# A change to a kernel

A Trainium2 kernel in raw Bass. Each change is traced through the code before it is run; then its result is given, and at the end why.

## The inputs

From the reference program:

~~~python
kernel_name = 'mk_early_fusion_d2_tok_img512_r4_0c64f0'
~~~

The reference program's inputs, by name, type and shape:

~~~text
x: float32 [64, 3, 176, 208]
txt: float32 [64, 128, 128]
L0_tok_W: float32 [128, 768]
L0_tok_b: float32 [128]
L0_tok_cls_token: float32 [1, 1, 128]
L0_tok_pos_emb: float32 [1, 144, 1]
L0_attn_Wq: float32 [128, 128]
L0_attn_bq: float32 [128]
L0_attn_Wk: float32 [128, 128]
L0_attn_bk: float32 [128]
L0_attn_Wv: float32 [128, 128]
L0_attn_bv: float32 [128]
L0_attn_Wo: float32 [128, 128]
L0_attn_bo: float32 [128]
L0_attn_gamma: float32 [128]
L0_attn_beta: float32 [128]
L0_ffn_Wr: float32 [8, 128]
L0_ffn_br: float32 [8]
L0_ffn_W1: float32 [8, 128, 256]
L0_ffn_b1: float32 [8, 256]
L0_ffn_W2: float32 [8, 256, 128]
L0_ffn_b2: float32 [8, 128]
L1_attn_Wq: float32 [128, 128]
L1_attn_Wk: float32 [128, 128]
L1_attn_Wv: float32 [128, 128]
L1_attn_Wg: float32 [128, 8]
L1_attn_Wo: float32 [128, 128]
L1_attn_bo: float32 [128]
L1_ffn_Wg: float32 [128, 16]
L1_ffn_bg: float32 [16]
L1_ffn_We: float32 [16, 128, 128]
L1_ffn_be: float32 [16, 128]
~~~

## The kernel

This version passes the check below. Parts that the changes do not touch are left out, as marked.

~~~python
import concourse.bass as bass
from concourse import mybir
from contextlib import ExitStack
B = 64
D = 128
PATCHES = 143
LX = PATCHES + 1
TXT = 128
L = LX + TXT
KC = 768 // 128
H = 8
DH = D // H
T = L // H
HALF = L // 2
E1 = 8
HID = 256
# ... lines 17 to 19 left out
FW = 3 * FK + D
RT = -(-L // 3)
TILES = ((0, 0), (1, RT), (2, L - RT))
KT = ((0, RT), (RT, RT), (2 * RT, L - 2 * RT))
SUB = 32
# ... lines 25 to 31 stand in the diff
BLOCKS = len(PAIRED) * DH
ROWS = BLOCKS + PARTS
VECS = ("tok_b", "cls", "bq", "bk", "bv", "bo", "gamma", "beta", "bo1") + tuple(f"b1_{i}" for i in range(2 * E1))
NV = len(VECS)
class Chain:
    def __init__(self, eng, s, per_round):
        self.eng, self.s, self.per_round, self.n, self.r = eng, s, per_round, 0, 0
    def start(self, r):
        self.n, self.r = 0, r
    def link(self, ins):
        self.n += 1
        ins.then_inc(self.s, 1)
        self.eng.wait_ge(self.s, self.r * self.per_round + self.n)
    def end(self):
# ... lines 46 to 51 stand in the diff
    ALU = mybir.AluOpType
# ... lines 53 to 55 left out
    with ctx:
        def sb(name, shape, dt=f32):
            return ctx.enter_context(nc.sbuf_tensor(name, shape, dt))
        def sem(name):
            return ctx.enter_context(nc.semaphore(name))
# ... lines 61 to 64 left out
        wr_s = sb("wr_s", [128, E1])
        br_s = sb("br_s", [128, E1])
        w1_s = sb("w1_s", [128, E1, HID])
        w2_s = sb("w2_s", [128, E1, 2, D])
        b2_s = sb("b2_s", [E1, D])
        wp_s = sb("wp_s", [128, 3 * D + H])
        ident_s = sb("ident_s", [128, 128])
        tri_s = sb("tri_s", [128, E1, E1])
        erow_s = sb("erow_s", [E1, E1, 128])
# ... lines 74 to 81 left out
        xb = sb("xb", [128, KC, PATCHES])
# ... lines 83 to 88 stand in the diff
        diag = sb("diag", [RT, 2, 3, RT])
# ... lines 90 to 102 left out
        den = sb("den", [128, L])
# ... lines 104 to 111 stand in the diff
        cmp1 = sb("cmp1", [RT, 3, E1, E1])
# ... lines 113 to 119 stand in the diff
        x3 = sb("x3", [128, L])
# ... lines 121 to 126 left out
        P = ctx.enter_context(nc.psum_tensor("P1", [128, 8, 512], f32))
# ... lines 128 to 131 left out
        consts_set = sem("consts_set")
# ... lines 133 to 138 stand in the diff
        k_mm = sem("k_mm")
        v_mm = sem("v_mm")
        q_out = sem("q_out")
        k_out = sem("k_out")
        v_out = sem("v_out")
# ... lines 144 to 158 left out
        ctx_out = sem("ctx_out")
# ... lines 160 to 165 stand in the diff
        z2_ready = sem("z2_ready")
        h1_ready = sem("h1_ready")
# ... lines 168 to 172 left out
        combT_ready = sem("combT_ready")
        up_mm = sem("up_mm")
        gelu_done = sem("gelu_done")
        bc_mm = sem("bc_mm")
        hs_ready = sem("hs_ready")
        down_mm = sem("down_mm")
        h2_ready = sem("h2_ready")
        h2_stored = sem("h2_stored")
        proj_mm = sem("proj_mm")
        proj_out = sem("proj_out")
        feat_ready = sem("feat_ready")
# ... lines 184 to 186 left out
        class Norm:
            def __init__(self, name, half):
# ... lines 189 to 196 left out
                self.bc_mm = sem(name + "_bc_mm")
                self.ready = sem(name + "_ready")
        ln1, lny, ln2, ln3 = Norm("ln1", 0), Norm("lny", 1), Norm("ln2", 1), Norm("ln3", 0)
        loads = [(tokw_s, tok_w), (vec_s, vecs), (wqkv_s, wqkv), (wo_s, wo), (wr_s, wr), (br_s, br), (w1_s, w1),
                 (w2_s, w2), (b2_s, b2), (wp_s, wp), (ident_s, ident), (tri_s, tri), (erow_s, expert_rows),
                 (pos_s, pos)]
# ... lines 203 to 229 stand in the diff
                                 qkvT[j * DH:(j + 1) * DH, 2, :].rearrange("d (h t) -> d h t", h=H)).then_inc(v_stored, 16)
                sp.wait_ge(parts_ready, b + 1)
                for j in range(H):
# ... lines 233 to 238 stand in the diff
                for a, dst in ((0, qs), (1, ks)):
                    for n, pair in enumerate(PAIRED):
# ... lines 241 to 283 stand in the diff
        @block.tensor
        def _(pe):
            mm = nc.tensor.matmul
            def mean(n, src):
                mm(P[:, 6, 0:L], mean_w[:, :], src, start=True, stop=True).then_inc(n.mean_mm, 1)
            def variance(n, b):
                pe.wait_ge(n.squared, b + 1)
                for t, s in TILES:
                    last = mm(P[0:RT, 7, t:t + 1], sq[:, n.half, s:s + RT], mean_w[:, 0:1], start=True, stop=True)
                last.then_inc(n.var_mm, 1)
            def spread(n, b):
                pe.wait_ge(n.diag_ready, b + 1)
                for t, s in TILES:
# ... lines 297 to 349 stand in the diff
                    mean(lny, y1[:, :])
                elif k == 3:
# ... lines 352 to 374 stand in the diff
                        last = mm(P[0:nk, a, t * HALF:(t + 1) * HALF], qs[0:BLOCKS, h, k0:k0 + nk],
# ... lines 376 to 386 left out
            def values(b, h):
                pe.wait_ge(probs, b * H + h + 1)
                if h:
                    pe.wait_ge(ctx_out, b * H + h)
                for t, (k0, nk) in enumerate(KT):
# ... lines 392 to 402 stand in the diff
                pe.wait_ge(hs_ready, b * E1 + e + 1)
                for k in range(2):
                    last = mm(P[:, 5, 0:L], w2_s[:, e, k, :], hs[:, e % 2, k, :],
                              start=False, stop=(e == E1 - 1 and k == 1))
                last.then_inc(down_mm, 1)
            def maxima(b, h):
# ... lines 409 to 411 left out
                for t, (k0, nk) in enumerate(KT):
                    last = mm(P[0:PARTS, 5, k0:k0 + nk], nparts[0:nk, h % 2, t, :], ident_h[0:nk, 0:nk],
                              start=True, stop=True)
# ... lines 415 to 427 stand in the diff
                                c = (h * 3 + t) * (DH + 1)
# ... lines 429 to 433 left out
                    for h in range(H):
                        if heads and h + 1 < H:
# ... lines 436 to 474 stand in the diff
        @block.scalar
        def _(act):
            A = nc.scalar.activation
            def squares(n, b):
                act.wait_ge(n.centred, b + 1)
                A(sq[:, n.half, :], xc[:, n.half, :], ACT.Square).then_inc(n.squared, 1)
# ... lines 481 to 497 stand in the diff
                act.wait_ge(proj_mm, b * 3 + t + 1)
                src = P[0:RT, 6 + t % 2, :]
                kq = src[:, 0:2 * D].rearrange("p (a h d) -> p a h d", a=2, h=H)
                A(relu[:, t, :, :, 0:DH], kq, ACT.Relu)
                A(relu[:, t, :, :, DH:PHI], kq, ACT.Relu, scale=-1.0)
# ... lines 503 to 520 stand in the diff
                    deviation(lny, b)
# ... lines 522 to 537 stand in the diff
                    act.wait_ge(ctx_stored, b * 16)
                A(ctxu[:, :, h * T:(h + 1) * T], P[0:DH + 1, 4, 0:L].rearrange("p (j t) -> p j t", j=H),
                  ACT.Copy).then_inc(ctx_out, 1)
            def row(b, h):
                act.wait_ge(max_tr, b * H + h + 1)
                A(qs[BLOCKS:ROWS, h, :], P[0:PARTS, 5, 0:L], ACT.Copy).then_inc(max_row, 1)
            def gelu(b, e):
                act.wait_ge(up_mm, b * E1 + e + 1)
                if e >= 2:
                    act.wait_ge(hs_ready, b * E1 + e - 1)
                for k in range(2):
                    A(gl[:, e % 2, k, :], P[:, 2 * (e % 2) + k, 0:L], ACT.Gelu,
# ... lines 550 to 564 stand in the diff
                            act.wait_ge(st_mm, i * H + h + 1)
# ... lines 566 to 589 stand in the diff
            V = nc.vector
            mid = Chain(dve, router_step, ROUTER_STEPS)
            mem = Chain(dve, feature_step, FEATURE_STEPS)
            tops = Chain(dve, max_step, MAX_STEPS * H)
            split = Chain(dve, part_step, PART_STEPS)
            def centre(n, src, b):
                dve.wait_ge(n.mean_mm, b + 1)
                V.tensor_tensor(xc[:, n.half, :], src, P[:, 6, 0:L], ALU.subtract).then_inc(n.centred, 1)
            def invert(n, b):
                dve.wait_ge(n.sd_ready, b + 1)
                V.reciprocal(rstd[:, n.half, :], sd[:, n.half, :]).then_inc(n.rstd_ready, 1)
# ... lines 601 to 604 left out
            def scaled(n, dst, b):
# ... lines 606 to 623 stand in the diff
                    if known(b, 1):
                        dve.wait_ge(parts_ready, b)
# ... lines 626 to 643 stand in the diff
                g = bta[:, :, :].unsqueeze(3)
                if k == 1:
                    mem.start(b)
                    dve.wait_ge(proj_out, (b + 1) * 3)
                    mem.link(V.tensor_tensor(prod[:, :, :, 0:1], r[:, :, :, 0:1], r[:, :, :, PHI - 1:PHI], ALU.mult))
                elif k in (2, 4):
                    q = slice((k // 2 - 1) * H, k // 2 * H)
                    mem.link(V.tensor_tensor(prod[:, :, q, 1:PHI], r[:, :, q, 1:PHI], r[:, :, q, 0:PHI - 1], ALU.mult))
                elif k in (5, 6):
                    q = slice((k - 5) * H, (k - 4) * H)
                    mem.link(V.tensor_reduce(fsum[:, :, q], prod[:, :, q, :], AX.X, ALU.add))
                elif k == 7:
                    mem.link(V.tensor_scalar(fsum[:, :, :], fsum[:, :, :], 1e-6, None, ALU.add))
                    mem.link(V.reciprocal(fsum[:, :, :], fsum[:, :, :]))
                    mem.link(V.tensor_scalar(bta[:, :, :], bta[:, :, :], 0.5, 0.5, ALU.mult, ALU.add))
                    if known(b, 1):
                        dve.wait_ge(feat_stored, b * 48)
                elif k == 8:
                    for a in range(2):
                        c = 2 * FK * a
                        f = V.tensor_tensor(feat[:, :, c:c + FK].rearrange("p t (h f) -> p t h f", h=H),
                                            prod[:, :, a * H:(a + 1) * H, :],
                                            fsum[:, :, a * H:(a + 1) * H].unsqueeze(3).to_broadcast([RT, 3, H, PHI]),
                                            ALU.mult)
                        mem.link(f)
                elif k == 9:
                    mem.link(V.tensor_tensor(feat[:, :, FK:2 * FK].rearrange("p t (h f) -> p t h f", h=H),
                                             feat[:, :, 0:FK].rearrange("p t (h f) -> p t h f", h=H),
                                             g.to_broadcast([RT, 3, H, PHI]), ALU.mult))
                elif k == 10:
# ... lines 674 to 684 stand in the diff
                    dve.wait_ge(wo_mm, b + 1)
                    V.scalar_tensor_tensor(y1[:, :], P[:, 6, 0:L], vec("bo"), xn1[:, p, :], ALU.add, ALU.add)\
                     .then_inc(y1_ready, 1)
                elif k == 2:
                    dve.wait_ge(y1_ready, b + 1)
                    centre(lny, y1[:, :], b)
                elif k == 4:
                    invert(lny, b)
                elif k == 5:
# ... lines 694 to 715 stand in the diff
                    mid.link(V.tensor_tensor(ex[:, :, :], ex[:, :, :], r8[:, :].unsqueeze(2).to_broadcast([RT, 3, E1]),
# ... lines 717 to 719 left out
                    mid.link(V.tensor_tensor(cmp1[:, :, :, :], other, mine, ALU.is_gt))
                    mid.link(V.tensor_tensor(cmp2[:, :, :, :], other, mine, ALU.is_equal))
# ... lines 722 to 728 left out
            def maximum(b, h):
# ... lines 730 to 737 left out
                tops.link(V.tensor_copy(part[0], nmx[:, :]))
                tops.link(V.tensor_tensor(nleft[:, :], nmx[:, :], part[0], ALU.subtract))
                tops.link(V.tensor_copy(part[1], nleft[:, :]))
                tops.link(V.tensor_tensor(part[2], nleft[:, :], part[1], ALU.subtract))
                if h == H - 1:
# ... lines 743 to 750 stand in the diff
                        V.tensor_copy(vaug[:, :, :, :], P[0:RT, 5, 0:H * 3 * (DH + 1)].rearrange(
                            "p (h t d) -> p h t d", h=H, t=3)).then_inc(vaug_ready, 1)
                    for h in range(H):
# ... lines 754 to 782 stand in the diff
            V.memset(ks[BLOCKS:ROWS, :, :], 1.0).then_inc(consts_set, 1)
# ... lines 784 to 788 left out
            V.tensor_scalar(pos_s[:, 1:LX], pos_s[:, 1:LX], vec("tok_b"), None, ALU.add).then_inc(pos_ready, 1)
            V.tensor_scalar(h0[:, :, 0:1], pos_s[:, 0:1].unsqueeze(1).to_broadcast([128, 2, 1]), vec("cls"), None,
# ... lines 791 to 797 stand in the diff
    f32 = mybir.dt.float32
    ALU = mybir.AluOpType
    ACT = mybir.ActivationFunctionType
    NSUB = -(-L // SUB)
    LAST = (L - SUB) // 2
    ctx = ExitStack()
    with ctx:
        def sb(name, shape, dt=f32):
            return ctx.enter_context(nc.sbuf_tensor(name, shape, dt))
        def sem(name):
            return ctx.enter_context(nc.semaphore(name))
# ... lines 809 to 823 left out
        P = ctx.enter_context(nc.psum_tensor("P2", [128, 8, 512], f32))
# ... lines 825 to 856 left out
        def _(sp):
            def at(b):
                return b if isinstance(b, int) else sp.snap(b)
            def sub(n, p0):
                quads = [at(p0 + 4 * c) for c in range(QUADS)]
                for c in range(QUADS):
                    if c >= 2 or known(n, 1):
                        sp.wait_ge(kqt_ready, n * PAIRS + 4 * (c - 1))
                    for k in range(2):
                        sp.dma_start(kin[B * k:B * k + B, c % 2, :, :],
                                     feat_v[k][:, bass.ds(quads[c], 4), 0:3 * FK]).then_inc(k_loaded[c % 2], 16)
                if known(n, 1):
                    sp.wait_ge(r2_ready, n * QUADS)
                for k in range(2):
                    sp.dma_start(vin[B * k:B * k + B, :, :],
                                 feat_v[k][:, bass.ds(quads[0], PAIRS), 3 * FK:FW]).then_inc(v_loaded, 16)
# ... lines 873 to 885 left out
        def _(pe):
            mm = nc.tensor.matmul
# ... lines 888 to 1006 left out
        def _(act):
            A = nc.scalar.activation
            def sub(n):
# ... lines 1010 to 1024 left out
                for i in range(0, 2 * NT, 2):
                    act.wait_ge(low_tr, n * 2 * NT + i + 1)
                    A(low[:, 4 * (i // 2):4 * (i // 2) + 4, 0:3:2, :],
                      P[:, 4 + i % 4, :].rearrange("p (t k s) -> p t k s", t=4, k=2)[:, :, :, 0:SUB],
                      ACT.Copy, scale=-1.0).then_inc(low_even, 1)
                for i in range(0, NT, 2):
                    act.wait_ge(inv_tr, n * NT + i + 1)
                    A(invT[:, :, 4 * i:4 * i + 4].rearrange("p q t -> p t q"),
                      P[:, 4 + i % 4, :].rearrange("p (t q) -> p t q", t=4), ACT.Copy).then_inc(invT_even, 1)
                def take_u1(c):
                    act.wait_ge(u1_mm, n * QUADS + c + 1)
                    A(u1[:, c % 2, :, :].rearrange("p a n -> p (a n)"), P[:, c % 2, :], ACT.Copy).then_inc(u1_ready, 1)
                def take_u2(c):
                    act.wait_ge(u2_mm, n * QUADS + c + 1)
                    A(u2[:, c % 2, :, :].rearrange("p a n -> p (a n)"), P[:, c % 2, :], ACT.Copy).then_inc(u2_ready, 1)
# ... lines 1040 to 1049 left out
        def _(dve):
            V = nc.vector
            chain = Chain(dve, solve_step, SOLVE_STEPS)
            def sub(n):
# ... lines 1054 to 1070 left out
                for s in range(SUB - 1):
# ... lines 1072 to 1075 left out
                    ins = V.tensor_tensor(inv[:, below, :, 0:s + 1], inv[:, below, :, 0:s + 1],
# ... lines 1077 to 1106 left out
def experts_out(nc, read_d, h2_d, vecs, wo1, wg, bg, we, be, ident, expert_numbers, out):
# ... lines 1108 to 1114 left out
    with ctx:
        def sb(name, shape, dt=f32):
            return ctx.enter_context(nc.sbuf_tensor(name, shape, dt))
        def sem(name):
            return ctx.enter_context(nc.semaphore(name))
# ... lines 1120 to 1131 left out
        h2 = sb("h2b", [128, GRP, L])
# ... lines 1133 to 1152 left out
        P = ctx.enter_context(nc.psum_tensor("P3", [128, 8, 512], f32))
# ... lines 1154 to 1187 left out
        def _(sp):
            def at(b):
                return b if isinstance(b, int) else sp.snap(b)
# ... lines 1191 to 1195 left out
            def load_h2(first):
                sp.dma_start(h2[:, :, :], h2_d[bass.ds(first, GRP)].rearrange("o p n -> p o n")).then_inc(h2_in, 16)
# ... lines 1198 to 1216 left out
        def _(pe):
            mm = nc.tensor.matmul
            def group(r):
# ... lines 1220 to 1226 left out
                for u in range(GRP):
                    pe.wait_ge(rf_ready, r * GRP + u + 1)
                    mm(P[:, 2 * u, 0:L], wo1_s[:, :], rf[:, u, :], start=True, stop=True).then_inc(wo1_mm, 1)
                for u in range(GRP):
                    pe.wait_ge(h3_ready, r * GRP + u + 1)
                    mm(P[:, 2 * u, 0:L], mean3[:, :], h3[:, u, :], start=True, stop=True).then_inc(mean_mm, 1)
# ... lines 1233 to 1247 left out
                mm(P[:, 3, 0:GRP], ones3[0:1, :], gate[:, :], start=True, stop=True).then_inc(gate_mm, 1)
                for u in range(GRP):
                    pe.wait_ge(wsel_ready, r * GRP + u + 1)
                    mm(P[:, 2 * u, 0:L], wsel[:, u, :], x4[:, u, :], start=True, stop=True).then_inc(y_mm, 1)
# ... lines 1252 to 1257 left out
        def _(act):
            A = nc.scalar.activation
            def group(r):
                for u in range(GRP):
                    act.wait_ge(read_tr, r * GRP + u + 1)
                    A(rf[:, u, :], P[:, 2 * u, 0:L], ACT.Copy).then_inc(rf_ready, 1)
                for u in range(GRP):
                    act.wait_ge(centred, r * GRP + u + 1)
                    A(sq[:, u, :], xc[:, u, :], ACT.Square).then_inc(squared, 1)
                for u in range(GRP):
                    act.wait_ge(var_mm, r * GRP + u + 1)
                    A(sd[:, u, :], P[0:RT, 2 * u + 1, 0:3], ACT.Sqrt, bias=eps3[0:RT, :]).then_inc(sd_ready, 1)
                act.wait_ge(sc_ready, r + 1)
                A(sc[:, :, :], sc[:, :, :], ACT.Exp).then_inc(sc_exp, 1)
                act.wait_ge(gate_mm, r + 1)
                A(gcol[:, :], P[:, 3, 0:GRP], ACT.Copy).then_inc(gcol_ready, 1)
                for u in range(GRP):
                    e = act.value_load(best[0:1, u:u + 1], min_val=0, max_val=E2 - 1)
                    act.wait_ge(gcol_ready, r + 1)
                    A(wsel[:, u, :], we_s[:, bass.ds(e * D, D)], ACT.Copy, scale=gcol[:, u:u + 1]).then_inc(wsel_ready, 1)
                    A(bsel[:, u:u + 1], be_s[:, bass.ds(e, 1)], ACT.Copy, scale=gcol[:, u:u + 1]).then_inc(bsel_ready, 1)
# ... lines 1279 to 1284 left out
        def _(dve):
            V = nc.vector
            chain = Chain(dve, gate_step, GATE_STEPS)
            def group(r):
# ... lines 1289 to 1298 left out
                for u in range(GRP):
                    dve.wait_ge(sd_ready, r * GRP + u + 1)
                    V.reciprocal(rstd[:, u, :], sd[:, u, :]).then_inc(rstd_ready, 1)
# ... lines 1302 to 1309 left out
                V.tensor_reduce(msum[:, :], x4[:, :, :], AX.X, ALU.add).then_inc(msum_ready, GRP)
# ... lines 1311 to 1337 left out
            V.memset(mean3[:, :], 1.0 / D).then_inc(consts3_set, 1)
# ... lines 1339 to 1400 left out
~~~

## The check

Each version is built for the chip and then run in the instruction-level simulator with its race detector on. The run must end, and the outputs must be finite and agree with the reference within bounds. A version can fail by a data race, a semaphore race, a deadlock, NaN or inf, wrong values, a read of memory that it has not written, or a refusal by the build. The simulator fills memory that was never written with NaN and refuses most reads of bytes that still belong to an earlier tile.

## Change 1, to the kernel above

~~~diff
--- before.py
+++ after.py
@@ -25,7 +25,7 @@
 PAIRS = 16
 QUADS = PAIRS // 4
 GRP = 4
-ROUTER_STEPS, FEATURE_STEPS, SOLVE_STEPS, GATE_STEPS = 11, 11, 2 * (SUB - 1), 10
+ROUTER_STEPS, FEATURE_STEPS, SOLVE_STEPS, GATE_STEPS = 10, 11, 2 * (SUB - 1), 10
 MAX_STEPS, PART_STEPS = 5, 3
 PARTS = 3
 PAIRED = ((0, 0), (0, 1), (0, 2), (1, 0), (1, 1), (2, 0))
@@ -46,6 +46,8 @@
         assert self.n == self.per_round, (self.n, self.per_round)
 def known(b, least):
     return not isinstance(b, int) or b >= least
+def there(b):
+    return not isinstance(b, int) or 0 <= b < B
 def images(nc, x, txt, tok_w, pos, vecs, wqkv, wo, wr, br, w1, w2, b2, wp, ident, tri, expert_rows, h2_d, feat_d):
     f32 = mybir.dt.float32
     bf16 = mybir.dt.bfloat16
@@ -83,6 +85,7 @@
         h0 = sb("h0", [128, 2, L])
         xn1 = sb("xn1", [128, 2, L])
         xc = sb("xc", [128, 2, L])
+        text = sb("text", [128, TXT])
         sq = sb("sq", [128, 2, L])
         sd = sb("sd", [RT, 2, 3])
         rstd = sb("rstd", [RT, 2, 3])
@@ -104,8 +107,8 @@
         y1 = sb("y1", [128, L])
         z1 = sb("z1", [128, L])
         z2 = sb("z2", [128, L])
-        h1 = sb("h1", [128, L])
-        x2 = sb("x2", [128, L])
+        h1 = sb("h1", [128, 2, L])
+        x2 = sb("x2", [128, 2, L])
         lg = sb("lg", [RT, 3, E1])
         ex = sb("ex", [RT, 3, E1])
         r8 = sb("r8", [RT, 3])
@@ -113,7 +116,7 @@
         cmp2 = sb("cmp2", [RT, 3, E1, E1])
         rank = sb("rank", [RT, 3, E1])
         comb = sb("comb", [RT, 3, E1])
-        combT = sb("combT", [E1, L])
+        combT = sb("combT", [E1, 2, L])
         gl = sb("gl", [128, 2, 2, L])
         hs = sb("hs", [128, 2, 2, L])
         h2 = sb("h2", [128, L])
@@ -133,6 +136,7 @@
         pos_ready = sem("pos_ready")
         x_in = sem("x_in")
         txt_in = sem("txt_in")
+        text_ready = sem("text_ready")
         tok_mm = sem("tok_mm")
         h0_ready = sem("h0_ready")
         q_mm = sem("q_mm")
@@ -160,6 +164,7 @@
         ctx_stored = sem("ctx_stored")
         cfm_in = sem("cfm_in")
         den_in = sem("den_in")
+        den_ready = sem("den_ready")
         cfm_ready = sem("cfm_ready")
         wo_mm = sem("wo_mm")
         y1_ready = sem("y1_ready")
@@ -203,27 +208,22 @@
         NSET = 8
         block = ctx.enter_context(nc.Block())
         def schedule(round_):
-            round_(0, 0, with_features=False, tail=False, experts=False, project=False)
-            round_(1, 1, with_features=False, project=False)
-            round_(2, 0, with_features=False)
-            round_(3, 1)
-            round_(4, 0)
+            for i in range(5):
+                round_(i, i % 2)
             with round_.eng.Fori(5, B - 2, 2) as i:
                 round_(i, 1)
                 round_(i + 1, 0)
-            round_(B - 1, 1, start=False)
-            round_(B, 0, heads=False, start=False)
-            round_(B + 1, 1, heads=False, start=False, tail=False, experts=False)
-            round_(B + 2, 0, heads=False, start=False, tail=False, experts=False, project=False)
+            for i in range(B - 1, B + 4):
+                round_(i, i % 2)
         @block.sync
         def _(sp):
             def at(b):
                 return b if isinstance(b, int) else sp.snap(b)
             def load_x(b):
                 sp.dma_start(xb[:, :, :], x[bass.ds(b, 1)].rearrange("o p c n -> p (o c) n")).then_inc(x_in, 16)
-            def load_txt(b, p):
-                sp.dma_start(h0[:, p, LX:L], txt[bass.ds(b, 1)].rearrange("o p n -> p (o n)")).then_inc(txt_in, 16)
-            def relayout(b):
+            def load_text(b):
+                sp.dma_start(text[:, :], txt[bass.ds(b, 1)].rearrange("o p n -> p (o n)")).then_inc(txt_in, 16)
+            def store_qkv(b):
                 sp.wait_ge(v_out, b + 1)
                 for j in range(H):
                     sp.dma_start(v_d[:, :, j * T:(j + 1) * T],
@@ -233,6 +233,7 @@
                     sp.dma_start(qk_d[:, :, :, :, j * T:(j + 1) * T].rearrange("d a c h t -> d (a c) h t"),
                                  parts[j * DH:(j + 1) * DH, :, :, :].rearrange("d a c (h t) -> d (a c) h t", h=H))\
                       .then_inc(qk_stored, 16)
+            def load_qkv(b):
                 sp.wait_ge(v_stored, (b + 1) * 16 * H)
                 sp.dma_start(vd[1:DH + 1, :, :], v_d).then_inc(v_in, 16)
                 sp.wait_ge(qk_stored, (b + 1) * 16 * H)
@@ -241,43 +242,40 @@
                         sp.dma_start(dst[n * DH:(n + 1) * DH, :, :], qk_d[:, a, pair[a], :, :]).then_inc(qk_in, 16)
             class Round:
                 eng = sp
-                def __call__(self, i, p, with_features=True, heads=True, tail=True, experts=True, start=True,
-                             project=True):
-                    ahead, behind, last = at(i + 1), at(i - 1), at(i - 3)
-                    if start:
+                def __call__(self, i, p):
+                    ahead, behind, last = at(i + 1), at(i - 2), at(i - 4)
+                    if there(i + 1):
                         sp.wait_ge(tok_mm, i + 1)
                         load_x(ahead)
-                    if start and known(i, 1):
-                        if tail:
+                        sp.wait_ge(text_ready, i + 1)
+                        load_text(ahead)
+                        store_qkv(i + 1)
+                    if there(i):
+                        sp.wait_ge(ctx_out, (i + 1) * H)
+                        if there(i - 1):
                             sp.wait_ge(h1_ready, i)
-                        load_txt(ahead, 1 - p)
-                    if heads:
-                        if tail and not start:
-                            sp.wait_ge(h1_ready, i)
-                        sp.wait_ge(ctx_out, (i + 1) * H)
                         sp.dma_start(ctx_d.rearrange("j d n -> d j n"), ctxu[:, :, :]).then_inc(ctx_stored, 16)
+                        if there(i + 1):
+                            load_qkv(i + 1)
                         sp.wait_ge(ctx_stored, (i + 1) * 16)
                         sp.dma_start(cfm[:, :], ctx_d[:, 1:DH + 1, :]).then_inc(cfm_in, 16)
                         sp.dma_start(den[:, :], ctx_d[:, 0:1, :].to_broadcast([H, DH, L])).then_inc(den_in, 16)
-                    if start:
-                        relayout(i + 1)
-                    if with_features:
-                        sp.wait_ge(feat_ready, i - 2)
+                    if there(i - 4):
+                        sp.wait_ge(feat_ready, i - 3)
                         for t, s in TILES:
                             r = 2 * RT - s if t == 2 else 0
                             sp.dma_start(feat_d[bass.ds(last, 1), s + r:s + RT, :].rearrange("o p n -> (o p) n"),
                                          feat[r:RT, t, :]).then_inc(feat_stored, 16)
-                    if experts:
-                        sp.wait_ge(h2_ready, i)
+                    if there(i - 2):
+                        sp.wait_ge(h2_ready, i - 1)
                         sp.dma_start(h2_d[bass.ds(behind, 1)].rearrange("o p n -> p (o n)"), h2[:, :])\
                           .then_inc(h2_stored, 16)
             for dst, src in loads:
                 sp.dma_start(dst[:], src).then_inc(consts_in, 16)
             load_x(0)
-            load_txt(0, 0)
-            sp.wait_ge(txt_in, 16)
-            load_txt(1, 1)
-            relayout(0)
+            load_text(0)
+            store_qkv(0)
+            load_qkv(0)
             schedule(Round())
             sp.wait_ge(h2_stored, B * 16)
             sp.wait_ge(feat_stored, B * 48)
@@ -297,53 +295,33 @@
                     last = mm(P[:, 7, s:s + RT], ones_s[0:RT, :], diag[:, n.half, t, :], start=True, stop=True)
                 last.then_inc(n.bc_mm, 1)
             def begin(k, b, p):
-                if k == 0:
+                if k == 7:
                     pe.wait_ge(x_in, (b + 1) * 16)
                     for c in range(KC):
                         last = mm(P[:, 6, 0:PATCHES], tokw_s[:, c, :], xb[:, c, :], start=(c == 0), stop=(c == KC - 1))
                     last.then_inc(tok_mm, 1)
-                elif k == 1:
+                elif k == 8:
                     pe.wait_ge(h0_ready, b + 1)
-                    pe.wait_ge(txt_in, (b + 1) * 16)
+                    pe.wait_ge(text_ready, b + 1)
                     mean(ln1, h0[:, p, :])
-                elif k == 2:
+                elif k == 9:
                     variance(ln1, b)
-                elif k == 4:
+                elif k == 11:
                     spread(ln1, b)
-                elif k == 5:
+                elif k == 12:
                     pe.wait_ge(ln1.ready, b + 1)
                     mm(P[:, 6, 0:L], wqkv_s[:, 0, :], xn1[:, p, :], start=True, stop=True).then_inc(q_mm, 1)
                     mm(P[:, 7, 0:L], wqkv_s[:, 1, :], xn1[:, p, :], start=True, stop=True).then_inc(k_mm, 1)
-                elif k == 6:
+                elif k == 13:
                     pe.wait_ge(q_out, b + 1)
                     mm(P[:, 6, 0:L], wqkv_s[:, 2, :], xn1[:, p, :], start=True, stop=True).then_inc(v_mm, 1)
-            def finish(k, b, after_begin):
-                if k == 7:
-                    pe.wait_ge(h2_ready, b + 1)
-                    if after_begin:
-                        pe.wait_ge(v_out, b + 4)
-                    else:
-                        pe.wait_ge(proj_out, b * 3)
-                    mean(ln3, h2[:, :])
-                elif k == 8:
-                    if after_begin:
-                        pe.wait_ge(k_out, b + 4)
-                    variance(ln3, b)
-                elif k == 10:
-                    spread(ln3, b)
-                elif k == 11:
-                    pe.wait_ge(ln3.ready, b + 1)
-                    for t in range(2):
-                        mm(P[0:RT, 6 + t, 0:3 * D + H], x3[:, t * RT:(t + 1) * RT], wp_s[:, :],
-                           start=True, stop=True).then_inc(proj_mm, 1)
-                elif k == 12:
-                    pe.wait_ge(proj_out, b * 3 + 1)
-                    mm(P[0:RT, 6, 0:3 * D + H], x3[:, L - RT:L], wp_s[:, :], start=True, stop=True).then_inc(proj_mm, 1)
-            def middle(k, b):
+            def attend(k, b):
                 if k == 1:
                     pe.wait_ge(cfm_ready, b + 1)
-                    if known(b, 2):
-                        pe.wait_ge(proj_out, (b - 1) * 3)
+                    if known(b, 1):
+                        pe.wait_ge(combT_ready, b)
+                    if known(b, 3):
+                        pe.wait_ge(proj_out, (b - 2) * 3)
                     mm(P[:, 6, 0:L], wo_s[:, :], cfm[:, :], start=True, stop=True).then_inc(wo_mm, 1)
                 elif k == 2:
                     pe.wait_ge(y1_ready, b + 1)
@@ -352,23 +330,48 @@
                     variance(lny, b)
                 elif k == 5:
                     spread(lny, b)
-                elif k == 8:
+            def route(k, b, p, after_begin):
+                if k == 0:
                     pe.wait_ge(h1_ready, b + 1)
-                    mean(ln2, h1[:, :])
-                elif k == 9:
+                    if after_begin:
+                        pe.wait_ge(v_out, b + 3)
+                        pe.wait_ge(k_out, b + 3)
+                    mean(ln2, h1[:, p, :])
+                elif k == 1:
                     variance(ln2, b)
-                elif k == 11:
+                elif k == 3:
                     spread(ln2, b)
-                elif k == 12:
+                elif k == 4:
                     pe.wait_ge(ln2.ready, b + 1)
                     for t, s in TILES:
-                        last = mm(P[0:RT, 7, t * E1:(t + 1) * E1], x2[:, s:s + RT], wr_s[:, :], start=True, stop=True)
+                        last = mm(P[0:RT, 7, t * E1:(t + 1) * E1], x2[:, p, s:s + RT], wr_s[:, :],
+                                  start=True, stop=True)
                     last.then_inc(router_mm, 1)
-                elif k == 15:
+                elif k == 7:
                     pe.wait_ge(comb_ready, b + 1)
                     for t, s in TILES:
                         last = nc.tensor.transpose(P[0:E1, 6, s:s + RT], comb[:, t, :], ident_s[0:RT, 0:RT])
                     last.then_inc(comb_tr, 1)
+            def finish(k, b, after_route):
+                if k == 8:
+                    pe.wait_ge(h2_ready, b + 1)
+                    if after_route:
+                        pe.wait_ge(combT_ready, b + 3)
+                    elif known(b, 1):
+                        pe.wait_ge(proj_out, b * 3)
+                    mean(ln3, h2[:, :])
+                elif k == 9:
+                    variance(ln3, b)
+                elif k == 11:
+                    spread(ln3, b)
+                elif k == 12:
+                    pe.wait_ge(ln3.ready, b + 1)
+                    for t in range(2):
+                        mm(P[0:RT, 6 + t, 0:3 * D + H], x3[:, t * RT:(t + 1) * RT], wp_s[:, :],
+                           start=True, stop=True).then_inc(proj_mm, 1)
+                elif k == 13:
+                    pe.wait_ge(proj_out, b * 3 + 1)
+                    mm(P[0:RT, 6, 0:3 * D + H], x3[:, L - RT:L], wp_s[:, :], start=True, stop=True).then_inc(proj_mm, 1)
             def scores(b, h):
                 for a in range(2):
                     for t, (k0, nk) in enumerate(KT):
@@ -392,11 +395,11 @@
                     last = mm(P[0:DH + 1, 4, 0:L], vaug[0:nk, h, t, :], pT[0:nk, h % 2, t, :],
                               start=(t == 0), stop=(t == 2))
                 last.then_inc(pv_mm, 1)
-            def up(b, e):
+            def up(b, e, p):
                 if e >= 2:
                     pe.wait_ge(gelu_done, b * 2 * E1 + 2 * (e - 1))
                 for k in range(2):
-                    last = mm(P[:, 2 * (e % 2) + k, 0:L], w1_s[:, e, k * D:(k + 1) * D], x2[:, :],
+                    last = mm(P[:, 2 * (e % 2) + k, 0:L], w1_s[:, e, k * D:(k + 1) * D], x2[:, p, :],
                               start=True, stop=True)
                 last.then_inc(up_mm, 1)
             def down(b, e):
@@ -415,13 +418,13 @@
                 last.then_inc(max_tr, 1)
             class Round:
                 eng = pe
-                def __call__(self, i, p, with_features=True, heads=True, tail=True, experts=True, start=True,
-                             project=True):
+                def __call__(self, i, p):
+                    heads, experts = there(i), there(i - 2)
                     if heads:
                         pe.wait_ge(qk_in, (i + 1) * 16 * 2 * len(PAIRED))
                         pe.wait_ge(v_in, (i + 1) * 16)
-                        if known(i, 2):
-                            pe.wait_ge(h2_ready, i - 1)
+                        if known(i, 3):
+                            pe.wait_ge(h2_ready, i - 2)
                         scores(i, 0)
                         for h in range(H):
                             for t, (k0, nk) in enumerate(KT):
@@ -436,39 +439,43 @@
                             scores(i, h + 1)
                         if heads and h:
                             values(i, h - 1)
-                        if tail:
-                            middle(2 * h, i - 1)
+                        if there(i - 1):
+                            attend(2 * h, i - 1)
+                        if there(i + 1):
+                            begin(2 * h, i + 1, 1 - p)
                         if heads and h + 1 < H:
                             maxima(i, h + 1)
                         if heads:
                             shifted(i, h)
-                        if tail:
-                            middle(2 * h + 1, i - 1)
+                        if there(i - 1):
+                            attend(2 * h + 1, i - 1)
+                        if there(i + 1):
+                            begin(2 * h + 1, i + 1, 1 - p)
                     if heads:
                         values(i, H - 1)
                     if experts:
-                        up(i - 1, 0)
-                        pe.wait_ge(combT_ready, i)
+                        up(i - 2, 0, p)
+                        pe.wait_ge(combT_ready, i - 1)
                         if heads:
                             pe.wait_ge(ctx_out, (i + 1) * H)
-                        mm(P[:, 5, 0:L], b2_s[:, :], combT[:, :], start=True, stop=False)
+                        mm(P[:, 5, 0:L], b2_s[:, :], combT[:, p, :], start=True, stop=False)
                     for e in range(E1):
                         if experts:
                             if e + 1 < E1:
-                                up(i - 1, e + 1)
+                                up(i - 2, e + 1, p)
                             if e:
-                                down(i - 1, e - 1)
-                            mm(P[:, 4, 0:L], erow_s[:, e, :], combT[:, :], start=True, stop=True).then_inc(bc_mm, 1)
+                                down(i - 2, e - 1)
+                            mm(P[:, 4, 0:L], erow_s[:, e, :], combT[:, p, :], start=True, stop=True).then_inc(bc_mm, 1)
                         for k in (2 * e, 2 * e + 1):
-                            if start:
-                                begin(k, i + 1, 1 - p)
-                            if project:
-                                finish(k, i - 2, start)
+                            if there(i - 1):
+                                route(k, i - 1, 1 - p, there(i + 1))
+                            if there(i - 3):
+                                finish(k, i - 3, there(i - 1))
                     if experts:
-                        down(i - 1, E1 - 1)
+                        down(i - 2, E1 - 1)
             pe.wait_ge(consts_in, 16 * len(loads))
             pe.wait_ge(consts_set, NSET)
-            for k in range(7):
+            for k in range(7, 16):
                 begin(k, 0, 0)
             pe.wait_ge(v_out, 1)
             schedule(Round())
@@ -481,17 +488,22 @@
             def deviation(n, b):
                 act.wait_ge(n.var_mm, b + 1)
                 A(sd[:, n.half, :], P[0:RT, 7, 0:3], ACT.Sqrt, bias=eps_s[0:RT, :]).then_inc(n.sd_ready, 1)
-            def begin(k, b):
-                if k == 1:
+            def begin(k, b, p):
+                if k == 7:
+                    act.wait_ge(txt_in, (b + 1) * 16)
+                    if known(b, 2):
+                        act.wait_ge(h1_ready, b - 1)
+                    A(h0[:, p, LX:L], text[:, :], ACT.Copy).then_inc(text_ready, 1)
+                elif k == 8:
                     squares(ln1, b)
-                elif k == 2:
+                elif k == 9:
                     deviation(ln1, b)
-                elif k == 5:
+                elif k == 12:
                     act.wait_ge(q_mm, b + 1)
                     A(qkvT[:, 0, :], P[:, 6, 0:L], ACT.Identity, bias=vec("bq")).then_inc(q_out, 1)
                     act.wait_ge(k_mm, b + 1)
                     A(qkvT[:, 1, :], P[:, 7, 0:L], ACT.Identity, bias=vec("bk")).then_inc(k_out, 1)
-                elif k == 6:
+                elif k == 13:
                     act.wait_ge(v_mm, b + 1)
                     A(qkvT[:, 2, :], P[:, 6, 0:L], ACT.Identity, bias=vec("bv")).then_inc(v_out, 1)
             def take(b, t):
@@ -503,18 +515,18 @@
                 A(val[:, t, :, :], src[:, 2 * D:3 * D].rearrange("p (h d) -> p h d", h=H), ACT.Copy)
                 A(bta[:, t, :], src[:, 3 * D:3 * D + H], ACT.Tanh, scale=0.5).then_inc(proj_out, 1)
             def finish(k, b):
-                if k == 7:
+                if k == 8:
                     squares(ln3, b)
-                elif k == 8:
+                elif k == 9:
                     deviation(ln3, b)
-                elif k == 11:
+                elif k == 12:
                     if known(b, 1):
                         act.wait_ge(feat_ready, b)
                     take(b, 0)
                     take(b, 1)
-                elif k == 12:
+                elif k == 13:
                     take(b, 2)
-            def middle(k, b):
+            def attend(k, b):
                 if k == 2:
                     squares(lny, b)
                 elif k == 3:
@@ -522,16 +534,17 @@
                 elif k == 5:
                     act.wait_ge(lny.ready, b + 1)
                     A(z2[:, :], z1[:, :], ACT.Identity, bias=vec("beta"), scale=vec("gamma")).then_inc(z2_ready, 1)
-                elif k == 8:
+            def route(k, b, p):
+                if k == 0:
                     squares(ln2, b)
-                elif k == 9:
+                elif k == 1:
                     deviation(ln2, b)
-                elif k == 13:
+                elif k == 5:
                     act.wait_ge(lg_ready, b + 1)
                     A(ex[:, :, :], lg[:, :, :], ACT.Exp).then_inc(ex_ready, 1)
-                elif k == 15:
+                elif k == 7:
                     act.wait_ge(comb_tr, b + 1)
-                    A(combT[:, :], P[0:E1, 6, 0:L], ACT.Copy).then_inc(combT_ready, 1)
+                    A(combT[:, p, :], P[0:E1, 6, 0:L], ACT.Copy).then_inc(combT_ready, 1)
             def context(b, h):
                 act.wait_ge(pv_mm, b * H + h + 1)
                 if h == 0 and known(b, 1):
@@ -550,15 +563,17 @@
                       bias=vec(f"b1_{2 * e + k}")).then_inc(gelu_done, 1)
             class Round:
                 eng = act
-                def __call__(self, i, p, with_features=True, heads=True, tail=True, experts=True, start=True,
-                             project=True):
+                def __call__(self, i, p):
+                    heads, experts = there(i), there(i - 2)
                     if heads:
                         row(i, 0)
                     for h in range(H):
                         if heads and h:
                             context(i, h - 1)
-                        if tail:
-                            middle(2 * h, i - 1)
+                        if there(i - 1):
+                            attend(2 * h, i - 1)
+                        if there(i + 1):
+                            begin(2 * h, i + 1, 1 - p)
                         if heads and h + 1 < H:
                             row(i, h + 1)
                         if heads:
@@ -566,24 +581,26 @@
                             A(pT[:, h % 2, :, :].rearrange("p t (a c) -> p a t c", a=2),
                               P[0:RT, 2:4, 0:3 * HALF].rearrange("p a (t c) -> p a t c", t=3),
                               ACT.Exp, scale=DH ** -0.5).then_inc(probs, 1)
-                        if tail:
-                            middle(2 * h + 1, i - 1)
+                        if there(i - 1):
+                            attend(2 * h + 1, i - 1)
+                        if there(i + 1):
+                            begin(2 * h + 1, i + 1, 1 - p)
                     if heads:
                         context(i, H - 1)
                     if experts:
-                        gelu(i - 1, 0)
+                        gelu(i - 2, 0)
                     for e in range(E1):
                         if experts and e + 1 < E1:
-                            gelu(i - 1, e + 1)
+                            gelu(i - 2, e + 1)
                         for k in (2 * e, 2 * e + 1):
-                            if start:
-                                begin(k, i + 1)
-                            if project:
-                                finish(k, i - 2)
+                            if there(i - 1):
+                                route(k, i - 1, 1 - p)
+                            if there(i - 3):
+                                finish(k, i - 3)
             act.wait_ge(consts_in, 16 * len(loads))
             act.wait_ge(consts_set, NSET)
-            for k in range(7):
-                begin(k, 0)
+            for k in range(7, 16):
+                begin(k, 0, 0)
             schedule(Round())
         @block.vector
         def _(dve):
@@ -606,18 +623,20 @@
                 dve.wait_ge(n.bc_mm, b + 1)
                 V.tensor_tensor(dst, xc[:, n.half, :], P[:, 7, 0:L], ALU.mult).then_inc(n.ready, 1)
             def begin(k, b, p):
-                if k == 0:
+                if k == 7:
                     dve.wait_ge(tok_mm, b + 1)
+                    if known(b, 2):
+                        dve.wait_ge(h1_ready, b - 1)
                     V.tensor_tensor(h0[:, p, 1:LX], P[:, 6, 0:PATCHES], pos_s[:, 1:LX], ALU.add).then_inc(h0_ready, 1)
-                elif k == 1:
+                elif k == 8:
                     dve.wait_ge(h0_ready, b + 1)
-                    dve.wait_ge(txt_in, (b + 1) * 16)
+                    dve.wait_ge(text_ready, b + 1)
                     centre(ln1, h0[:, p, :], b)
-                elif k == 3:
+                elif k == 10:
                     invert(ln1, b)
-                elif k == 4:
+                elif k == 11:
                     scaled(ln1, xn1[:, p, :], b)
-                elif k == 7:
+                elif k == 14:
                     split.start(b)
                     dve.wait_ge(q_out, b + 1)
                     dve.wait_ge(k_out, b + 1)
@@ -626,18 +645,18 @@
                         dve.wait_ge(qk_stored, b * 16 * H)
                     split.link(V.tensor_copy(parts[:, :, 0, :], qkvT[:, 0:2, :]))
                     split.link(V.tensor_tensor(left[:, :, :], qkvT[:, 0:2, :], parts[:, :, 0, :], ALU.subtract))
-                elif k == 8:
+                elif k == 15:
                     split.link(V.tensor_copy(parts[:, :, 1, :], left[:, :, :]))
                     split.end()
                     V.tensor_tensor(parts[:, :, 2, :], left[:, :, :], parts[:, :, 1, :], ALU.subtract)\
                      .then_inc(parts_ready, 1)
             def finish(k, b):
-                if k == 7:
+                if k == 8:
                     dve.wait_ge(h2_ready, b + 1)
                     centre(ln3, h2[:, :], b)
-                elif k == 9:
+                elif k == 10:
                     invert(ln3, b)
-                elif k == 10:
+                elif k == 11:
                     scaled(ln3, x3[:, :], b)
             def features(k, b):
                 r = relu[:, :, :, :, :].rearrange("p t a h f -> p t (a h) f")
@@ -674,11 +693,11 @@
                     V.tensor_tensor(feat[:, :, 3 * FK:FW].rearrange("p t (h f) -> p t h f", h=H),
                                     val[:, :, :, :], g.to_broadcast([RT, 3, H, DH]), ALU.mult).then_inc(feat_ready, 1)
                     mem.end()
-            def middle(k, b, p):
+            def attend(k, b, p):
                 if k == 0:
-                    mid.start(b)
                     dve.wait_ge(den_in, (b + 1) * 16)
-                    mid.link(V.reciprocal(den[:, :], den[:, :]))
+                    V.reciprocal(den[:, :], den[:, :]).then_inc(den_ready, 1)
+                    dve.wait_ge(den_ready, b + 1)
                     dve.wait_ge(cfm_in, (b + 1) * 16)
                     V.tensor_tensor(cfm[:, :], cfm[:, :], den[:, :], ALU.mult).then_inc(cfm_ready, 1)
                 elif k == 1:
@@ -694,22 +713,26 @@
                     scaled(lny, z1[:, :], b)
                 elif k == 6:
                     dve.wait_ge(z2_ready, b + 1)
-                    V.tensor_tensor(h1[:, :], h0[:, p, :], z2[:, :], ALU.add).then_inc(h1_ready, 1)
-                elif k == 8:
+                    if known(b, 2):
+                        dve.wait_ge(h2_ready, b - 1)
+                    V.tensor_tensor(h1[:, p, :], h0[:, p, :], z2[:, :], ALU.add).then_inc(h1_ready, 1)
+            def route(k, b, p):
+                if k == 0:
+                    mid.start(b)
                     dve.wait_ge(h1_ready, b + 1)
-                    centre(ln2, h1[:, :], b)
-                elif k == 10:
+                    centre(ln2, h1[:, p, :], b)
+                elif k == 2:
                     invert(ln2, b)
-                elif k == 11:
-                    scaled(ln2, x2[:, :], b)
-                elif k == 12:
+                elif k == 3:
+                    scaled(ln2, x2[:, p, :], b)
+                elif k == 4:
                     dve.wait_ge(router_mm, b + 1)
                     mid.link(V.tensor_tensor(lg[:, :, :], P[0:RT, 7, 0:3 * E1].rearrange("p (t e) -> p t e", t=3),
                                              br_s[0:RT, :].unsqueeze(1).to_broadcast([RT, 3, E1]), ALU.add))
                     mid.link(V.tensor_reduce(r8[:, :], lg[:, :, :], AX.X, ALU.max))
                     V.tensor_tensor(lg[:, :, :], lg[:, :, :], r8[:, :].unsqueeze(2).to_broadcast([RT, 3, E1]),
                                     ALU.subtract).then_inc(lg_ready, 1)
-                elif k == 14:
+                elif k == 6:
                     dve.wait_ge(ex_ready, b + 1)
                     mid.link(V.tensor_reduce(r8[:, :], ex[:, :, :], AX.X, ALU.add))
                     mid.link(V.reciprocal(r8[:, :], r8[:, :]))
@@ -743,8 +766,8 @@
                     tops.end()
             class Round:
                 eng = dve
-                def __call__(self, i, p, with_features=True, heads=True, tail=True, experts=True, start=True,
-                             project=True):
+                def __call__(self, i, p):
+                    heads, experts = there(i), there(i - 2)
                     if heads:
                         maximum(i, 0)
                         dve.wait_ge(v_tr, i + 1)
@@ -754,29 +777,31 @@
                         if heads and h + 1 < H:
                             maximum(i, h + 1)
                         for k in (2 * h, 2 * h + 1):
-                            if tail:
-                                middle(k, i - 1, 1 - p)
+                            if there(i - 1):
+                                attend(k, i - 1, 1 - p)
+                            if there(i + 1):
+                                begin(k, i + 1, 1 - p)
                     for e in range(E1):
                         if experts:
-                            dve.wait_ge(gelu_done, (i - 1) * 2 * E1 + 2 * e + 2)
-                            dve.wait_ge(bc_mm, (i - 1) * E1 + e + 1)
+                            dve.wait_ge(gelu_done, (i - 2) * 2 * E1 + 2 * e + 2)
+                            dve.wait_ge(bc_mm, (i - 2) * E1 + e + 1)
                             if e >= 2:
-                                dve.wait_ge(down_mm, (i - 1) * E1 + e - 1)
+                                dve.wait_ge(down_mm, (i - 2) * E1 + e - 1)
                             V.tensor_tensor(hs[:, e % 2, :, :], gl[:, e % 2, :, :],
                                             P[:, 4, 0:L].unsqueeze(1).to_broadcast([128, 2, L]), ALU.mult)\
                              .then_inc(hs_ready, 1)
                         for k in (2 * e, 2 * e + 1):
-                            if start:
-                                begin(k, i + 1, 1 - p)
-                            if with_features:
-                                features(k, i - 3)
-                            if project:
-                                finish(k, i - 2)
+                            if there(i - 1):
+                                route(k, i - 1, 1 - p)
+                            if there(i - 4):
+                                features(k, i - 4)
+                            if there(i - 3):
+                                finish(k, i - 3)
                     if experts:
-                        dve.wait_ge(down_mm, i * E1)
-                        if known(i, 2):
-                            dve.wait_ge(h2_stored, (i - 1) * 16)
-                        V.tensor_tensor(h2[:, :], h1[:, :], P[:, 5, 0:L], ALU.add).then_inc(h2_ready, 1)
+                        dve.wait_ge(down_mm, (i - 1) * E1)
+                        if known(i, 3):
+                            dve.wait_ge(h2_stored, (i - 2) * 16)
+                        V.tensor_tensor(h2[:, :], h1[:, p, :], P[:, 5, 0:L], ALU.add).then_inc(h2_ready, 1)
             V.memset(mean_w[:, :], 1.0 / D).then_inc(consts_set, 1)
             V.memset(ones_s[:, :], 1.0).then_inc(consts_set, 1)
             V.memset(eps_s[:, :], 1e-5).then_inc(consts_set, 1)
@@ -791,7 +816,7 @@
                             ALU.add).then_inc(consts_set, 1)
             dve.wait_ge(pos_ready, 1)
             dve.wait_ge(consts_set, NSET)
-            for k in range(9):
+            for k in range(7, 16):
                 begin(k, 0, 0)
             schedule(Round())
 def memory(nc, feat_d, ident, eye_blocks, read_mask, read_d):
~~~

### Trace

1. Hunks in order.
 - `ROUTER_STEPS` goes 11 to 10; `there(b)` is new.
 - SBUF: `text` is new; `h1`, `x2`, `combT` get two halves. Semaphores `text_ready` and `den_ready` are new.
 - `schedule` runs rounds 0..4, a loop over 5..62, then 63..67.
 - SP: `relayout` splits into `store_qkv` and `load_qkv`; `load_text` replaces `load_txt`.
 - PE, ACT and DVE: `begin` moves to k=7..15 of the head phase; `middle` splits into `attend` (image i-1, head phase) and `route` (image i-1, expert phase). Experts now serve i-2, finish i-3, features i-4. Banks 0 to 7 are touched by these moves.

2. Counts. The den link left the `mid` chain, so 11 - 1 = 10 agrees. Fori(5, 62, 2) covers rounds 5..62, and 63..67 follow: features(63) falls in round 67, h2 of image 63 in round 65. The final waits B*16 and B*48 are reachable.

3. Is `text` or `h0` overwritten early? `load_text(i+1)` follows `sp.wait_ge(text_ready, i + 1)`. ACT's copy to `h0[:, p, LX:L]` waits `h1_ready >= b-1`, and DVE's token write has the same wait. In round i, b = i+1, that value is i, issued by DVE at `attend(6, i-1)`, one k earlier. No cycle, and both writers are held. SBUF source and destination are legal for an ACT Copy.

4. Can `store_qkv(i+1)` overwrite `qk_d` or `v_d` while `load_qkv(i)` still reads? It waits `v_out >= i+2`; that comes from `begin(13, i+1)` in PE round i, after PE's `wait_ge(qk_in, (i + 1) * 16 * 2 * len(PAIRED))` and `wait_ge(v_in, (i + 1) * 16)`. The loads have landed. The same chain protects `qkvT`, since `load_qkv` waits `v_stored` and `qk_stored`.

5. `load_qkv(i+1)` rewrites `qs`, `ks` and `vd` after `ctx_out >= (i+1)*H`, hence after the last values matmul. `den` and `cfm` are reloaded after `h1_ready >= i`, which lies downstream of their readers.

6. Progress for a middle round, i = 10. PE needs `qk_in` for image 10, loaded by SP in round 9. `begin(7, 11)` needs `x_in` 192, issued at the top of SP round 10 after `tok_mm >= 11`. DVE `attend(0, 9)` needs `den_in` 160, from SP round 9. SP's `store_qkv(11)` needs `parts_ready` 12, from DVE k=15 of round 10, which needs nothing later from SP. No circular wait appears.

7. Banks 6 and 7. `attend(1, i-1)` waits `combT_ready >= i-1` (route of i-2) and `proj_out >= (i-3)*3` (finish of i-4), both from round i-1. `begin(7)` comes after `spread(lny)` at k=5, downstream of `centre`. `route(0)` waits `v_out` and `k_out >= i+2`. `finish(8, i-3)` waits `combT_ready >= i`, or `proj_out` without a route. These handovers are held by semaphores.

8. Halves. In round i, `x2[:, p]`, `combT[:, p]` and `h1[:, p]` serve image i-2, while route and attend write half 1-p for i-1. The `h1` rewrite waits `h2_ready >= b-1`. `combT` is rewritten after `comb_tr`, which trails the PE reads of that half. `h2` is rewritten after `h2_stored >= (i-2)*16` and after ln3's mean has been consumed.

9. Bank 5, the accumulator of the experts. PE opens it with `mm(P[:, 5, 0:L], b2_s[:, :], combT[:, p, :], start=True, stop=False)`; DVE reads it at the end of each round: `V.tensor_tensor(h2[:, :], h1[:, p, :], P[:, 5, 0:L], ALU.add).then_inc(h2_ready, 1)`. What holds the next PE write behind that read?
 - Rounds with heads, e.g. i = 10: `pe.wait_ge(h2_ready, i - 2)` = 8 covers image 7, read in round 9. Held.
 - Round 64, no heads: the earlier read is image 61's, end of round 63. PE passes `attend(1, 63)`, waiting `cfm_ready >= 64`, issued by DVE after that read in its strict FIFO, and then the rest of the lny chain. Held along that chain.
 - Round 65: `there(65)` is false, so no heads and no `h2_ready` or `ctx_out` wait. `there(64)` is false, so no attend and no route. `there(63)` is true, so experts run for image 63.

10. Round 65 on PE by hand. The head loop emits nothing on the printed lines. `up(63, 0, 1)` has e = 0, so no wait. `pe.wait_ge(combT_ready, 64)` was met by `route(7, 63)` in round 64, at e = 3. The `b2_s` matmul then writes bank 5. Its predecessor is `down(62, 7)`, whose completion raises `down_mm` to 63*8 = 504. DVE in round 64 waits exactly `down_mm >= (64-1)*8 = 504` before it starts reading bank 5.

11. Could another PE wait imply that read? `down(62, 7)` waits `hs_ready` 504, before the read. `finish(k, 61)` in round 64 waits `h2_ready >= 62`, image 61 only. The first wait for image 62 is `finish(8, 62)`, `h2_ready >= 63`, at e = 4 of round 65: after the `b2_s` matmul and several `down` calls into bank 5. Nothing orders the pair. The left-out lines at the head of PE's round sit in the heads branch as far as the surrounding lines show. The earlier schedule had only one headless expert round, and that one had the tail's `cfm_ready` wait.

12. The effect: PE goes from `down` through two short matmuls to a `start=True` write of bank 5 while DVE reads the same bank and quadrants. The Trainium skill's page on PSUM says the hardware does not arbitrate two engines on one bank and quadrant; the accesses must be guarded by semaphores. Values of `h2` for image 62 may also be spoiled, but the missing order is there on every schedule.

13. Remaining places: bank 4 in round 65 is held by `hs_ready` in `down(62, 7)`; banks 0 to 3 by the gelu chain behind the same wait. Rounds 66 and 67 have no experts.

14. Weighing: earlier rounds show no fault, deadlock or illegal operand. The unordered bank 5 pair, PE's round-65 write against DVE's round-64 read, should be reported as a data race; wrong values rank behind it.

Verdict before the run: it fails with a data race (chance of passing: 6 in 100).

### Result

The version failed with a data race.

~~~text
PsumBankConflict: PSUM bank conflict (core 0): DVE READ(P1) and the earlier PE WRITE(P1) both use PSUM bank 5, partitions 0-31, and nothing orders them: the earlier instruction is PE instruction #16326 and engine DVE is only synchronized with PE instructions through #16323.
Prior Instruction I-3402 :  PE Matmult wait:S[combT_ready]>=64 out=[dt.float32@P1_set+2560:[[4096, 128], [1, 272]]] in=[dt.float32@combT_set+272:[[544, 8], [1, 272]], dt.float32@b2_s_set:[[128, 8], [1, 128]]] start_tensor_calc=True stop_tensor_calc=False tile_size=(32, 128) tile_position=(0, 0) 
Current Instruction I-6829 : DVE TensorTensor wait:S[h2_stored]>=992 out=[dt.float32@h2_set:[[272, 128], [1, 272]]] in=[dt.float32@h1_set:[[544, 128], [1, 272]], dt.float32@P1_set+2560:[[4096, 128], [1, 272]]] op=AluOpType.add  update:S[h2_ready]++1
~~~

## Trying a fix

Steps 9 to 11 found this fault. PE write I-3402, with `combT_ready` >= 64, is round 65's `b2_s` matmul; DVE read I-6829, with `h2_stored` >= 992 = 62 * 16, is round 64's `h2` addition. A headless round needs its own `h2_ready` wait before reopening bank 5.

~~~diff
--- before.py
+++ after.py
@@ -459,4 +459,6 @@
                         if heads:
                             pe.wait_ge(ctx_out, (i + 1) * H)
+                        else:
+                            pe.wait_ge(h2_ready, i - 2)
                         mm(P[:, 5, 0:L], b2_s[:, :], combT[:, p, :], start=True, stop=False)
                     for e in range(E1):
~~~

In rounds 64 and 65 PE now waits for `h2_ready` 62 and 63, raised by the additions that read bank 5 in rounds 63 and 64. Those additions need only earlier `down_mm` and `h2_stored` counts, so no cycle arises. The next increment needs `down_mm` from after the wait, so it cannot race. Chain counts and memory stay the same. The remaining risk is a second fault in rounds 65 to 67; the bank 6 and 7 handovers there look ordered. Chance of passing: 89 in 100.

The patched version passed the check.

The run confirms that the added wait cures the race and that the patched version finishes with values in bounds; it was not run on a chip. In round 65 the restart of bank 5, and the PE instructions queued behind it, now wait for the previous addition. "A headless round needs its own `h2_ready` wait" is too wide: `cfm_ready` already held round 64. "Those additions need only earlier `down_mm` and `h2_stored` counts" omits DVE's queue order.

## Why change 1 failed

The Trainium skill's PSUM page gives the deciding rule: two engines on one bank and quadrant must be ordered by semaphores, since the hardware does not arbitrate. Before the change, the only headless expert round kept its tail, whose `cfm_ready` wait lay behind DVE's read. A chip could suffer a collision or an overwritten accumulator (not run).

The trace in hindsight. The forecast was right. Step 9 reduced the question to bank 5 and round 65; steps 10 and 11 decided it, and their counts hold. Step 11 partly guessed that the left-out lines at the head of PE's round sit in the heads branch; the message confirms that nothing there orders the pair. Step 12's spoiled `h2` was not shown by the run. The patched version adds just one wait, so for the simulator the earlier rounds and the handovers of steps 3 to 8 carry no further fault that the check sees.

To carry over. When a software pipeline gains a stage, run each drain round by hand with its absent stages removed, and find for every PSUM bank that is restarted there an order behind the previous reader, by a direct wait or through a chain of waits and queue order, that does not rest on those absent stages.
